# A change to a kernel

A Trainium2 kernel in Tile for eight cores. Each change is traced through the code before it is run; then its result is given, and at the end why.

## The inputs

From the reference program:

~~~python
kernel_name = 'mk_seq_postln_d1_jaxref_r4_78abd4'
~~~

The reference program's inputs, by name, type and shape, before any split over the cores:

~~~text
L0_attn_x: bfloat16 [8, 1024, 256]
L0_attn_c_attn_w: bfloat16 [768, 256]
L0_attn_c_attn_b: bfloat16 [768]
L0_attn_q2l_w: bfloat16 [32, 16]
L0_attn_q2l_b: bfloat16 [32]
L0_attn_kv2l_w: bfloat16 [32, 16]
L0_attn_kv2l_b: bfloat16 [32]
L0_attn_l2o_w: bfloat16 [16, 32]
L0_attn_l2o_b: bfloat16 [16]
L0_attn_wqk_w: bfloat16 [32, 32]
L0_attn_wqk_b: bfloat16 [32]
L0_attn_cproj_w: bfloat16 [256, 256]
L0_attn_cproj_b: bfloat16 [256]
L0_ffn_gate_w: bfloat16 [256, 8]
L0_ffn_w1: bfloat16 [8, 256, 512]
L0_ffn_b1: bfloat16 [8, 512]
L0_ffn_ln1_g: bfloat16 [8, 512]
L0_ffn_ln1_b: bfloat16 [8, 512]
L0_ffn_w2: bfloat16 [8, 512, 256]
L0_ffn_b2: bfloat16 [8, 256]
L0_ffn_ln_g: bfloat16 [256]
L0_ffn_ln_b: bfloat16 [256]
~~~

## The kernel

This version passes the check below. Lines that stand in the diff are not repeated here, as marked.

~~~python
import ml_dtypes
import numpy as np
# ... lines 3 to 9 stand in the diff
ALU = mybir.AluOpType
ACTF = mybir.ActivationFunctionType
AX = mybir.AxisListType
T, C, H, HD, L = 1024, 256, 16, 16, 32
NT = 8
E, DH = 8, 512
SCALE = L ** -0.5
# ... lines 17 to 24 stand in the diff
    ident = np.eye(128, dtype=np.float32)
    m16 = (p[:, None] // 16 == np.arange(8)[None, :]).astype(np.float32)
    m32 = (p[:, None] // 32 == np.arange(4)[None, :]).astype(np.float32)
    R = np.zeros((32, 32), np.float32)
    for i in range(16):
        R[2 * i, 2 * i + 1] = -1.0
        R[2 * i + 1, 2 * i] = 1.0
    Rbd = np.kron(np.eye(4, dtype=np.float32), R)
    rep4 = np.zeros((128, 128), np.float32)
    rep4[:32] = np.tile(np.eye(32, dtype=np.float32), (1, 4))
    sel = np.zeros((128, 8, 128), np.float32)
    for e in range(8):
# ... lines 37 to 43 stand in the diff
    sin = np.repeat(np.sin(fr), 2, -1).T
    cs = np.stack([np.tile(cos, (4, 1)), np.tile(sin, (4, 1))], 1).astype(bf)
    return small, cs
def kernel(tc, ins, outs):
    nc = tc.nc
    out = outs[0]
    V, S, PE, G, SY = nc.vector, nc.scalar, nc.tensor, nc.gpsimd, nc.sync
    g = lambda n: (lambda t: t[tuple(slice(None) for _ in t.shape)])(ins["L0_" + n])
    small_np, cs_np = _tables()
# ... lines 53 to 64 stand in the diff
        def mps(shape, dt=F32, name="m"):
            return ps_m.tile(shape, dt, name=name, tag="m")
        xt = cst.tile([128, NT, C], BF, name="xt")
        xsrc = g("attn_x")[0].rearrange("(t p) c -> p t c", p=128)
        tab = cst.tile([128, NS], BF, name="tab")
        cw = cst.tile([128, 6, C], BF, name="cw")
        SY.dma_start(out=tab[:], in_=small_d[:, :])
        SY.dma_start(out=cw[:], in_=g("attn_c_attn_w").rearrange("(c p) k -> p c k", p=128))
        SY.dma_start(out=xt[:, 0:2, :], in_=xsrc[:, 0:2, :])
        q2l = cst.tile([32, 16], BF, name="q2l")
        kv2l = cst.tile([32, 16], BF, name="kv2l")
        l2o = cst.tile([16, 32], BF, name="l2o")
        wqk = cst.tile([32, 32], BF, name="wqk")
        S.dma_start(out=q2l[:], in_=g("attn_q2l_w")[:, :])
        S.dma_start(out=kv2l[:], in_=g("attn_kv2l_w")[:, :])
        S.dma_start(out=l2o[:], in_=g("attn_l2o_w")[:, :])
        S.dma_start(out=wqk[:], in_=g("attn_wqk_w")[:, :])
        cs = cst.tile([128, 2, T], BF, name="cs")
        S.dma_start(out=cs[:], in_=cs_d[:, :, :])
        cb = cst.tile([128, 6], BF, name="cb")
        colb = cst.tile([32, 4], BF, name="colb")
        with nc.allow_non_contiguous_dma(reason="small bias columns"):
            G.dma_start(out=cb[:], in_=g("attn_c_attn_b").rearrange("(c p) -> p c", p=128))
            for k, n in enumerate(["attn_q2l_b", "attn_kv2l_b", "attn_wqk_b"]):
                G.dma_start(out=colb[:, k:k + 1], in_=g(n).unsqueeze(1))
            G.dma_start(out=colb[0:16, 3:4], in_=g("attn_l2o_b").unsqueeze(1))
        SY.dma_start(out=xt[:, 2:8, :], in_=xsrc[:, 2:8, :])
        cpw = cst.tile([128, 2, C], BF, name="cpw")
        SY.dma_start(out=cpw[:], in_=g("attn_cproj_w").rearrange("(c p) k -> p c k", p=128))
        rows = cst.tile([128, C], BF, name="rows")
        V.memset(rows[:], 0.0)
# ... lines 96 to 120 stand in the diff
        m32 = tab[:, o:o + 4]; o += 4
# ... lines 122 to 130 stand in the diff
                            in1=mask.unsqueeze(2).to_broadcast([128, n, w]), op=ALU.mult)
            return t
        def rep_transpose(src, rows_, width, reps, name):
            r = wk.tile([rows_, reps, width], BF, name="rp" + name, tag="rp")
            V.tensor_copy(out=r[:], in_=src.unsqueeze(1).to_broadcast([rows_, reps, width]))
            p = mps([reps * width, rows_], BF, name="rt" + name)
            PE.transpose(p[:], r[:].rearrange("p a b -> p (a b)"), ident[0:rows_, 0:rows_])
            return p, r
        pq, _ = rep_transpose(q2l[:], 32, 16, 8, "q")
        bdq = blockdiag(pq[:], 8, 32, m16, "bdq")
        pk, kvrep = rep_transpose(kv2l[:], 32, 16, 8, "k")
        bdk = blockdiag(pk[:], 8, 32, m16, "bdk")
        pr = mps([32, 16])
        PE.matmul(pr[:], lhsT=RT[0:32, :], rhs=kv2l[:], start=True, stop=True)
        kv2lR = cst.tile([32, 16], BF, name="kv2lR")
        V.tensor_copy(out=kv2lR[:], in_=pr[:])
        pkr, _ = rep_transpose(kv2lR[:], 32, 16, 8, "kr")
        bdkR = blockdiag(pkr[:], 8, 32, m16, "bdkR")
        pw, _ = rep_transpose(wqk[:], 32, 32, 4, "w")
        wbd = blockdiag(pw[:], 4, 32, m32, "wbd")
        wbd2 = wbd[:].rearrange("p a b -> p (a b)")
        pwr = mps([128, 128])
        PE.matmul(pwr[:], lhsT=Rbd, rhs=wbd2, start=True, stop=True)
        wbdR = cst.tile([128, 128], BF, name="wbdR")
        V.tensor_copy(out=wbdR[:], in_=pwr[:])
        pl = mps([32, 16], BF)
        PE.transpose(pl[:], l2o[:], ident[0:16, 0:16])
        l2oT = cst.tile([32, 16], BF, name="l2oT")
        V.tensor_copy(out=l2oT[:], in_=pl[:])
        l2oTr = cst.tile([32, 8, 16], BF, name="l2oTr")
        V.tensor_copy(out=l2oTr[:], in_=l2oT[:].unsqueeze(1).to_broadcast([32, 8, 16]))
        kvrep2 = cst.tile([32, 8, 16], BF, name="kvrep2")
        V.tensor_copy(out=kvrep2[:], in_=kv2l[:].unsqueeze(1).to_broadcast([32, 8, 16]))
        pM = mps([128, 16])
        PE.matmul(pM[:], lhsT=kvrep2[:].rearrange("p a b -> p (a b)"), rhs=l2oT[:], start=True, stop=True)
        bdM = blockdiag(pM[:], 8, 16, m16, "bdM")
        bdM2 = bdM[:].rearrange("p a b -> p (a b)")
        bias = cst.tile([128, 3, 4], F32, name="bias")
        for which, bd, rc0, colk in ((0, bdq, 0, 0), (1, bdk, 2, 1), (2, bdkR, 2, 1)):
            pb = mps([128, 4])
            bd2 = bd[:].rearrange("p a b -> p (a b)")
            if which == 2:
                prb = mps([32, 1])
                PE.matmul(prb[:], lhsT=RT[0:32, :], rhs=colb[:, 1:2], start=True, stop=True)
                rb = cst.tile([32, 1], BF, name="rb")
                V.tensor_copy(out=rb[:], in_=prb[:])
                bcol = rb[:]
            else:
                bcol = colb[:, colk:colk + 1]
            for grp in range(4):
                PE.matmul(pb[:, grp:grp + 1], lhsT=bd2[:, (grp % 2) * 128:(grp % 2) * 128 + 128],
                          rhs=cb[:, rc0 + grp // 2:rc0 + grp // 2 + 1], start=True, stop=False, skip_group_check=True)
                PE.matmul(pb[:, grp:grp + 1], lhsT=rep4[0:32, :], rhs=bcol, start=False, stop=True, skip_group_check=True)
            V.tensor_copy(out=bias[:, which, :], in_=pb[:])
        bwq = cst.tile([128, 1], F32, name="bwq")
        pbw = mps([128, 1])
        PE.matmul(pbw[:], lhsT=rep4[0:32, :], rhs=colb[:, 2:3], start=True, stop=True)
        V.tensor_copy(out=bwq[:], in_=pbw[:])
        rep16 = cst.tile([16, 8, 16], BF, name="rep16")
        V.tensor_copy(out=rep16[:], in_=ident[0:16, 0:16].unsqueeze(1).to_broadcast([16, 8, 16]))
        pcy = mps([128, 2])
        for rc in range(2):
            PE.matmul(pcy[:, rc:rc + 1], lhsT=bdM2, rhs=cb[:, 4 + rc:5 + rc], start=True, stop=False, skip_group_check=True)
            PE.matmul(pcy[:, rc:rc + 1], lhsT=l2oTr[:].rearrange("p a b -> p (a b)"), rhs=colb[:, 1:2], start=False, stop=False, skip_group_check=True)
            PE.matmul(pcy[:, rc:rc + 1], lhsT=rep16[:].rearrange("p a b -> p (a b)"), rhs=colb[0:16, 3:4], start=False, stop=True, skip_group_check=True)
        cy = cst.tile([128, 2], F32, name="cy")
        V.tensor_copy(out=cy[:], in_=pcy[:])
        cyb = cst.tile([128, 2, 128], BF, name="cyb")
        V.tensor_copy(out=cyb[:], in_=cy[:].unsqueeze(2).to_broadcast([128, 2, 128]))
        cpT = cst.tile([128, 2, C], BF, name="cpT")
        for ic in range(2):
            pt = mps([128, C], BF)
            for oc in range(2):
                PE.transpose(pt[:, oc * 128:oc * 128 + 128], cpw[:, oc, ic * 128:ic * 128 + 128], ident)
            V.tensor_copy(out=cpT[:, ic, :], in_=pt[:])
# ... lines 206 to 212 stand in the diff
        for nm, bd, rc0 in (("q", bdq, 0), ("k", bdk, 2), ("r", bdkR, 2)):
            A[nm] = cst.tile([128, 2, 512], BF, name="A" + nm)
            for ic in range(2):
                pa = ps_s.tile([128, 512], F32, name="pa", tag="s")
                for rc in range(2):
                    PE.matmul(pa[:, rc * 256:rc * 256 + 256], lhsT=cw[:, rc0 + rc, ic * 128:ic * 128 + 128],
                              rhs=bd[:].rearrange("p a b -> p (a b)"), start=True, stop=True, skip_group_check=True)
                S.copy(out=A[nm][:, ic, :], in_=pa[:])
        Mv = cst.tile([128, 2, 256], BF, name="Mv")
        for ic in range(2):
            pa = ps_s.tile([128, 256], F32, name="pa", tag="s")
            for rc in range(2):
# ... lines 225 to 231 stand in the diff
        G.memset(qz[:].rearrange("p a b c d -> p (a b c d)"), 0.0)
        V.memset(va[:, :, :, 16:17], 1.0)
        def project(t0, n):
            N = n * 128
            ts = slice(t0 * 128, t0 * 128 + N)
            for ic in range(2):
                p = mps([128, N], BF)
                for k in range(n):
                    PE.transpose(p[:, k * 128:k * 128 + 128], xt[:, t0 + k, ic * 128:ic * 128 + 128], ident)
                V.tensor_copy(out=xT[:, ic, ts], in_=p[:])
            for grp in range(4):
                gs = slice(grp * 128, grp * 128 + 128)
                prods = {}
                for nm in ("q", "k", "r"):
                    p = mps([128, N])
                    for ic in range(2):
                        PE.matmul(p[:], lhsT=A[nm][:, ic, gs], rhs=xT[:, ic, ts], start=(ic == 0), stop=(ic == 1))
                    prods[nm] = p
                    if nm == "q":
                        qc = wk.tile([128, N], BF, name="qc", tag="qc")
                        qs = wk.tile([128, N], BF, name="qs", tag="qs")
                        V.scalar_tensor_tensor(out=qc[:], in0=p[:], scalar=bias[:, 0, grp:grp + 1], in1=cs[:, 0, ts], op0=ALU.add, op1=ALU.mult)
                        V.scalar_tensor_tensor(out=qs[:], in0=p[:], scalar=bias[:, 0, grp:grp + 1], in1=cs[:, 1, ts], op0=ALU.add, op1=ALU.mult)
                    else:
                        ci = 0 if nm == "k" else 1
                        kc = wk.tile([128, N], BF, name="kc" + nm, tag="kc" + nm)
                        V.scalar_tensor_tensor(out=kc[:], in0=p[:], scalar=bias[:, 1 + ci, grp:grp + 1], in1=cs[:, ci, ts], op0=ALU.add, op1=ALU.mult)
                        prods[nm] = kc
                G.tensor_tensor(out=kT[:, grp, ts], in0=prods["k"][:], in1=prods["r"][:], op=ALU.add)
                pf = mps([128, N])
                PE.matmul(pf[:], lhsT=wbd2, rhs=qc[:], start=True, stop=False)
                PE.matmul(pf[:], lhsT=wbdR[:], rhs=qs[:], start=False, stop=True)
                qf = wk.tile([128, N], BF, name="qf", tag="qf")
                V.tensor_scalar(out=qf[:], in0=pf[:], scalar1=bwq[:, 0:1], scalar2=None, op0=ALU.add)
                for r in range(4):
                    eng = V if r < 2 else G
                    eng.tensor_copy(out=qz[32 * r:32 * r + 32, grp, t0:t0 + n, r, :],
                                    in_=qf[32 * r:32 * r + 32, :].rearrange("p (a b) -> p a b", a=n))
            for k in range(n):
                p = mps([128, 256])
                for ic in range(2):
# ... lines 273 to 295 stand in the diff
            for j in range(i + 1):
                for u in range(2):
                    ps = ps_s.tile([128, 2, 512], F32, name="ps", tag="s")
                    for c in range(2):
                        grp = 2 * u + c
                        PE.matmul(ps[:, c, :], lhsT=kT[:, grp, j * 128:j * 128 + 128],
                                  rhs=qz[:, grp, i].rearrange("p a b -> p (a b)"), start=True, stop=True)
                    P = pp.tile([128, 8, 128], BF, name="P", tag="P")
                    S.activation(out=P[:], in_=ps[:].rearrange("p c (a b) -> p (c a) b", a=4), func=ACTF.Exp, scale=SCALE, bias=shiftc[:, 0:1])
                    if j == i:
                        G.affine_select(out=P[:], in_=P[:], pattern=[[0, 8], [1, 128]], compare_op=ALU.is_ge,
                                        fill=0.0, base=0, channel_multiplier=-1)
                    for k in range(8):
                        h = 8 * u + k
                        PE.matmul(O[:, h * VW:h * VW + VW], lhsT=P[:, k, :], rhs=va[:, j, h, :],
# ... lines 311 to 319 stand in the diff
            y = wk.tile([128, H, HD], BF, name="y", tag="y")
            V.tensor_tensor(out=y[:], in0=O3[:, :, 0:16], in1=rl[:].unsqueeze(2).to_broadcast([128, H, HD]), op=ALU.mult)
            y2 = y[:].rearrange("p h d -> p (h d)")
            pt = mps([128, 2, 128], BF)
            for fc in range(2):
                PE.transpose(pt[:, fc, :], y2[:, fc * 128:fc * 128 + 128], ident)
            yT = wk.tile([128, 2, 128], BF, name="yT", tag="yT")
            V.tensor_copy(out=yT[:], in_=pt[:])
            pz = mps([128, C])
            for fc in range(2):
                PE.matmul(pz[:], lhsT=yT[:, fc, :], rhs=cpT[:, fc, :], start=(fc == 0), stop=(fc == 1))
            xc = wk.tile([128, C], F32, name="xc", tag="xc")
            G.tensor_tensor(out=xc[:], in0=xt[:, i, :], in1=crow[:], op=ALU.add)
            r = wk.tile([128, C], F32, name="r", tag="r")
# ... lines 334 to 357 stand in the diff
            V.max_index(out=i8[:], in_max=m8[:], in_values=lg[:])
            fi = wk.tile([128, 2], F32, name="fi", tag="fi")
            V.tensor_copy(out=fi[:], in_=i8[:, 0:2])
# ... lines 361 to 429 stand in the diff
            cc.wait_inc(recv, 16, acquire=[every[:]])
        for r in range(8):
            SY.dma_start(out=out[r].rearrange("(t p) c -> p t c", p=128), in_=every[:, r, :].rearrange("p (t c) -> p t c", t=NT))
~~~

## The check

Each version is built for the chip and then run in the instruction-level simulator with its race detector on. The run must end, and the outputs must be finite and agree with the reference within bounds. A version can fail by a data race, a semaphore race, a deadlock, NaN or inf, wrong values, a read of memory that it has not written, or a refusal by the build. The simulator fills memory that was never written with NaN and refuses most reads of bytes that still belong to an earlier tile. Tile gives a tile its slot at its first write; tiles of one tag take their slots in the order in which the code first writes them, while other ready work may be reordered; a deadlock over slots is found when the kernel is built.

## Change 1, to the kernel above

~~~diff
--- before.py
+++ after.py
@@ -3,7 +3,6 @@
 import concourse.bass as bass
 import concourse.tile as tile
 from concourse import mybir
-from concourse.kernels.custom_comms.mesh import tile_mesh_allgather_device
 BF = mybir.dt.bfloat16
 F32 = mybir.dt.float32
 U32 = mybir.dt.uint32
@@ -17,8 +16,15 @@
 SHIFT = 20.0
 EPS = 1e-5
 VW = 17
+CHUNKS = ((0, 1, 2, 3, 4, 5, 6, 7),)
+R8 = ("core_a", "core_b", "hbm")
 def input_shard_spec():
-    return {"L0_attn_x": (("core_a", "core_b", "hbm"), None, None)}
+    return {
+        "L0_attn_x": (R8, None, None),
+        "L0_ffn_w1": (R8, None, None),
+        "L0_ffn_b1": (R8, None),
+        "L0_ffn_ln1_g": (R8, None),
+    }
 def _tables():
     bf = ml_dtypes.bfloat16
     p = np.arange(128)
@@ -37,7 +43,13 @@
         sel[e, e, :] = 1.0
     RT = np.zeros((128, 32), np.float32)
     RT[:32] = R.T
-    small = np.concatenate([ident, m16, m32, Rbd, rep4, RT, sel.reshape(128, -1)], 1).astype(bf)
+    tri = (p[:, None] < p[None, :]).astype(np.float32)
+    on = np.ones((128, 128), np.float32)
+    neg0 = np.zeros((128, 128), np.float32)
+    neg0[0] = -1.0 / 256
+    sel1 = np.zeros((128, 128), np.float32)
+    sel1[1] = 1.0
+    small = np.concatenate([ident, m16, m32, Rbd, rep4, RT, sel[:, 0], tri, on, on / 256, neg0, sel1], 1).astype(bf)
     inv = 1.0 / 10000.0 ** (np.arange(0, L, 2, dtype=np.float32) / L)
     fr = np.outer(np.arange(T, dtype=np.float32), inv)
     cos = np.repeat(np.cos(fr), 2, -1).T
@@ -53,12 +65,11 @@
     small_d = nc.inline_tensor(small_np, "smalltab")
     cs_d = nc.inline_tensor(cs_np, "cstab")
     NS = small_np.shape[1]
-    cp = tc.alloc_tile_pool(name="cp", bufs=1) if False else None
     from contextlib import ExitStack
     with ExitStack() as st:
         cst = st.enter_context(tc.sbuf_pool(name="cst", bufs=1))
         wk = st.enter_context(tc.sbuf_pool(name="wk", bufs=2))
-        pp = st.enter_context(tc.sbuf_pool(name="pp", bufs=4))
+        pp = st.enter_context(tc.sbuf_pool(name="pp", bufs=3))
         ps_s = st.enter_context(tc.psum_pool(name="ps_s", bufs=2))
         ps_o = st.enter_context(tc.psum_pool(name="ps_o", bufs=2))
         ps_m = st.enter_context(tc.psum_pool(name="ps_m", bufs=2))
@@ -96,25 +107,23 @@
         G.dma_start(out=rows[0:1, :], in_=g("attn_cproj_b").unsqueeze(0))
         gw = cst.tile([128, 2, E], BF, name="gw")
         G.dma_start(out=gw[:], in_=g("ffn_gate_w").rearrange("(c p) e -> p c e", p=128))
-        w1 = cst.tile([128, E, 2, DH], BF, name="w1")
+        w1 = cst.tile([128, 2, DH], BF, name="w1")
+        g1 = cst.tile([128, DH], BF, name="g1")
+        b1 = cst.tile([1, DH], BF, name="b1")
         w2 = cst.tile([128, E, 4, C], BF, name="w2")
-        b1 = cst.tile([128, DH], BF, name="b1")
-        b2 = cst.tile([128, C], BF, name="b2")
-        V.memset(b1[:], 0.0)
-        V.memset(b2[:], 0.0)
-        G.dma_start(out=b1[0:8, :], in_=g("ffn_b1")[:, :])
-        G.dma_start(out=b2[0:8, :], in_=g("ffn_b2")[:, :])
-        g1 = cst.tile([128, E, DH], BF, name="g1")
         be1 = cst.tile([128, E, DH], BF, name="be1")
         gf = cst.tile([128, C], BF, name="gf")
         bfi = cst.tile([128, C], BF, name="bfi")
-        G.dma_start(out=g1[:], in_=g("ffn_ln1_g").flatten().partition_broadcast(128).rearrange("p (e h) -> p e h", e=E))
-        G.dma_start(out=be1[:], in_=g("ffn_ln1_b").flatten().partition_broadcast(128).rearrange("p (e h) -> p e h", e=E))
-        G.dma_start(out=gf[:], in_=g("ffn_ln_g").partition_broadcast(128))
-        G.dma_start(out=bfi[:], in_=g("ffn_ln_b").partition_broadcast(128))
+        SY.dma_start(out=w1[:], in_=g("ffn_w1")[0].rearrange("(c p) h -> p c h", p=128))
+        SY.dma_start(out=g1[:], in_=g("ffn_ln1_g")[0].partition_broadcast(128))
+        SY.dma_start(out=b1[:], in_=g("ffn_b1"))
+        V.memset(be1[:], 0.0)
         for e in range(E):
-            SY.dma_start(out=w1[:, e], in_=g("ffn_w1")[e].rearrange("(c p) h -> p c h", p=128))
             SY.dma_start(out=w2[:, e], in_=g("ffn_w2")[e].rearrange("(c p) d -> p c d", p=128))
+        SY.dma_start(out=be1[1:2, :, 0:C], in_=g("ffn_b2").unsqueeze(0))
+        SY.dma_start(out=be1[0:1], in_=g("ffn_ln1_b").unsqueeze(0))
+        SY.dma_start(out=gf[:], in_=g("ffn_ln_g").partition_broadcast(128))
+        SY.dma_start(out=bfi[:], in_=g("ffn_ln_b").partition_broadcast(128))
         o = 0
         ident = tab[:, 0:128]; o = 128
         m16 = tab[:, o:o + 8]; o += 8
@@ -122,9 +131,58 @@
         Rbd = tab[:, o:o + 128]; o += 128
         rep4 = tab[:, o:o + 128]; o += 128
         RT = tab[:, o:o + 32]; o += 32
-        sel = tab[:, o:o + 1024].rearrange("p (e k) -> p e k", e=8)
+        sel0 = tab[:, o:o + 128]; o += 128
+        tri = tab[:, o:o + 128]; o += 128
+        ones = tab[:, o:o + 128]; o += 128
+        ones256 = tab[:, o:o + 128]; o += 128
+        neg0 = tab[:, o:o + 128]; o += 128
+        sel1 = tab[:, o:o + 128]; o += 128
         neghalf = cst.tile([128, 1], F32, name="neghalf")
         V.memset(neghalf[:], -0.5)
+        def prep_expert():
+            wmine = cst.tile([128, 1408], BF, name="wmine")
+            wc = cst.tile([128, 2, DH], BF, name="wc")
+            b1p = cst.tile([128, DH], BF, name="b1p")
+            V.memset(b1p[:], 0.0)
+            for k in range(3):
+                src = b1[:] if k == 2 else w1[:, k, :]
+                n = 1 if k == 2 else 128
+                dst = b1p[0:1, :] if k == 2 else wc[:, k, :]
+                sm = wk.tile([128, 1], F32, name="sm", tag="sm")
+                V.tensor_reduce(out=sm[0:n], in_=src, op=ALU.add, axis=AX.X)
+                mn = wk.tile([128, 1], F32, name="mn", tag="mn")
+                V.tensor_scalar(out=mn[0:n], in0=sm[0:n], scalar1=1.0 / DH, scalar2=None, op0=ALU.mult)
+                V.tensor_scalar(out=dst, in0=src, scalar1=mn[0:n, 0:1], scalar2=None, op0=ALU.subtract)
+            pr_ = mps([128, DH])
+            PE.matmul(pr_[:], lhsT=ones256, rhs=wc[:, 0, :], start=True, stop=False)
+            PE.matmul(pr_[:], lhsT=ones256, rhs=wc[:, 1, :], start=False, stop=False)
+            PE.matmul(pr_[:], lhsT=neg0, rhs=b1p[:], start=False, stop=True)
+            wp = cst.tile([128, 2, DH], BF, name="wp")
+            for k in range(2):
+                V.scalar_tensor_tensor(out=wp[:, k, :], in0=pr_[:], scalar=-1.0, in1=wc[:, k, :], op0=ALU.mult, op1=ALU.add)
+                G.tensor_tensor(out=wmine[:, k * DH:k * DH + DH], in0=wp[:, k, :], in1=g1[:], op=ALU.mult)
+            pT = mps([128, 4, C], BF)
+            for hc in range(4):
+                for k in range(2):
+                    PE.transpose(pT[:, hc, k * 128:k * 128 + 128], wp[:, k, hc * 128:hc * 128 + 128], ident)
+            wpT = cst.tile([128, 4, C], BF, name="wpT", tag="wc")
+            V.tensor_copy(out=wpT[:], in_=pT[:])
+            pG = mps([128, 3, 128])
+            for hc in range(4):
+                PE.matmul(pG[:, 0:2, :].rearrange("p a b -> p (a b)"), lhsT=wpT[:, hc, 0:128], rhs=wpT[:, hc, :],
+                          start=(hc == 0), stop=(hc == 3), skip_group_check=True)
+            for hc in range(4):
+                PE.matmul(pG[:, 2, :], lhsT=wpT[:, hc, 128:256], rhs=wpT[:, hc, 128:256],
+                          start=False, stop=(hc == 3), skip_group_check=True)
+            V.tensor_scalar(out=wmine[:, 1024:1152], in0=pG[:, 0, :], scalar1=1.0 / DH, scalar2=None, op0=ALU.mult)
+            V.tensor_scalar(out=wmine[:, 1152:1280], in0=pG[:, 1, :], scalar1=2.0 / DH, scalar2=None, op0=ALU.mult)
+            V.tensor_scalar(out=wmine[:, 1280:1408], in0=pG[:, 2, :], scalar1=1.0 / DH, scalar2=None, op0=ALU.mult)
+            wall = cst.tile([128, 8, 1408], BF, name="wall")
+            with tc.collective(replica_groups=[list(range(8))], shared_outs=[wall[:]], sems=1) as cc:
+                (recv,) = cc.sems
+                cc.remote_dma_broadcast_einops(wall[:], wmine[:], remote_sem=recv, repeat="R p f -> S p R f")
+                cc.wait_inc(recv, 16, acquire=[wall[:]])
+            return wall
         def blockdiag(src_rep, n, w, mask, name):
             t = cst.tile([128, n, w], BF, name=name)
             V.tensor_tensor(out=t[:], in0=src_rep.unsqueeze(1).to_broadcast([128, n, w]),
@@ -206,7 +264,7 @@
         pcr = mps([128, C])
         PE.matmul(pcr[:], lhsT=cyb[:, 0, :], rhs=cpT[:, 0, :], start=True, stop=False)
         PE.matmul(pcr[:], lhsT=cyb[:, 1, :], rhs=cpT[:, 1, :], start=False, stop=False)
-        PE.matmul(pcr[:], lhsT=sel[:, 0, :], rhs=rows[:], start=False, stop=True)
+        PE.matmul(pcr[:], lhsT=sel0, rhs=rows[:], start=False, stop=True)
         crow = cst.tile([128, C], F32, name="crow")
         V.tensor_copy(out=crow[:], in_=pcr[:])
         A = {}
@@ -225,7 +283,7 @@
                 PE.matmul(pa[:, rc * 128:rc * 128 + 128], lhsT=cw[:, 4 + rc, ic * 128:ic * 128 + 128], rhs=bdM2,
                           start=True, stop=True, skip_group_check=True)
             S.copy(out=Mv[:, ic, :], in_=pa[:])
-        xT = cst.tile([128, 2, T], BF, name="xT")
+        xT = cst.tile([128, 2, T], BF, name="xT", tag="xTm")
         kT = cst.tile([128, 4, T], BF, name="kT")
         qz = cst.tile([128, 4, NT, 4, 128], BF, name="qz", tag="big")
         va = cst.tile([128, NT, H, VW], BF, name="va")
@@ -273,23 +331,42 @@
                     PE.matmul(p[:], lhsT=xT[:, ic, (t0 + k) * 128:(t0 + k + 1) * 128], rhs=Mv[:, ic, :], start=(ic == 0), stop=(ic == 1))
                 V.tensor_copy(out=va[:, t0 + k, :, 0:16], in_=p[:].rearrange("p (h d) -> p h d", h=H))
         x1 = cst.tile([128, NT, C], F32, name="x1")
-        x1T = cst.tile([128, 2, T], BF, name="x1T")
-        cmb = cst.tile([128, NT, 128], BF, name="cmb")
-        cmbf = cst.tile([128, NT, E], F32, name="cmbf")
-        V.memset(cmb[:], 0.0)
+        x1b = cst.tile([128, NT, C], F32, name="x1b")
+        shiftc = cst.tile([128, 1], F32, name="shiftc")
+        V.memset(shiftc[:], -SHIFT)
+        ebase = cst.tile([128, 1], F32, name="ebase")
+        V.memset(ebase[:], float(np.e))
         iota8 = cst.tile([128, 8], F32, name="iota8")
-        for k in range(8):
-            V.memset(iota8[:, k:k + 1], float(k))
+        G.iota(iota8[:], pattern=[[1, 8]], base=0, channel_multiplier=0, allow_small_or_imprecise_dtypes=True)
+        iotam = cst.tile([128, 24], F32, name="iotam")
+        G.iota(iotam[:], pattern=[[1, 24]], base=0, channel_multiplier=0, allow_small_or_imprecise_dtypes=True)
+        thr = cst.tile([128, 8], F32, name="thr")
+        G.iota(thr[:], pattern=[[128, 8]], base=0, channel_multiplier=0, allow_small_or_imprecise_dtypes=True)
+        lem = cst.tile([128, 8, 8], F32, name="lem")
+        V.tensor_tensor(out=lem[:], in0=iota8[:].unsqueeze(1).to_broadcast([128, 8, 8]),
+                        in1=iota8[:].unsqueeze(2).to_broadcast([128, 8, 8]), op=ALU.is_le)
+        wgt = cst.tile([128, NT, 2], F32, name="wgt")
+        ohs = cst.tile([128, NT, 2, 8], F32, name="ohs")
+        psel = cst.tile([128, NT, 2], F32, name="psel")
+        runs = cst.tile([128, len(CHUNKS), 8], BF, name="runs")
+        V.memset(runs[:], 0.0)
+        pgs = mps([128, E])
+        for fc in range(2):
+            PE.matmul(pgs[:], lhsT=ones, rhs=gw[:, fc, :], start=(fc == 0), stop=(fc == 1))
+        gsum = cst.tile([128, E], F32, name="gsum")
+        V.tensor_copy(out=gsum[:], in_=pgs[:])
+        def rstd(var, n, name):
+            ve = wk.tile([128, n], F32, name="ve" + name, tag="ve" + name)
+            G.tensor_scalar(out=ve[:], in0=var, scalar1=EPS, scalar2=None, op0=ALU.add)
+            rs = wk.tile([128, n], F32, name="rs" + name, tag="rs" + name)
+            G.tensor_tensor(out=rs[:], in0=ve[:], in1=neghalf[:].to_broadcast([128, n]), op=ALU.pow)
+            return rs
         def layernorm_stats(src, name):
             stt = wk.tile([128, 6], F32, name="st" + name, tag="st")
             mv = wk.tile([128, 2], F32, name="mv" + name, tag="mv")
             V.bn_stats(out=stt[:], in_=src)
             V.bn_aggr(out=mv[:], in_=stt[:])
-            ve = wk.tile([128, 1], F32, name="ve" + name, tag="ve")
-            G.tensor_scalar(out=ve[:], in0=mv[:, 1:2], scalar1=EPS, scalar2=None, op0=ALU.add)
-            rs = wk.tile([128, 1], F32, name="rs" + name, tag="rs")
-            G.tensor_tensor(out=rs[:], in0=ve[:], in1=neghalf[:], op=ALU.pow)
-            return mv, rs
+            return mv, rstd(mv[:, 1:2], 1, name)
         def attention(i):
             O = ps_o.tile([128, H * VW], F32, name="O", tag="o")
             first = True
@@ -311,9 +388,9 @@
                                   start=first, stop=(j == i), skip_group_check=True)
                         first = False
             return O
-        shiftc = cst.tile([128, 1], F32, name="shiftc")
-        V.memset(shiftc[:], -SHIFT)
-        def post(i, O):
+        def post(i, O, wall):
+            ci = [c for c, ch in enumerate(CHUNKS) if i in ch][0]
+            cap = 128 * len(CHUNKS[ci])
             O3 = O[:].rearrange("p (h d) -> p h d", h=H)
             rl = wk.tile([128, H], F32, name="rl", tag="rl")
             V.reciprocal(out=rl[:], in_=O3[:, :, 16])
@@ -334,24 +411,23 @@
             V.tensor_tensor(out=r[:], in0=pz[:], in1=xc[:], op=ALU.add)
             mv, rs = layernorm_stats(r[:], "a")
             V.tensor_scalar(out=x1[:, i, :], in0=r[:], scalar1=mv[:, 0:1], scalar2=rs[:, 0:1], op0=ALU.subtract, op1=ALU.mult)
-            xb = wk.tile([128, C], BF, name="xb", tag="xb")
-            V.tensor_copy(out=xb[:], in_=x1[:, i, :])
+            G.tensor_tensor(out=x1b[:, i, :], in0=x1[:, i, :], in1=bfi[:], op=ALU.add)
+            xh = wk.tile([128, C], BF, name="xh", tag="xh")
+            V.tensor_scalar(out=xh[:], in0=x1[:, i, :], scalar1=1.0, scalar2=None, op0=ALU.add)
             xlo = wk.tile([128, C], BF, name="xlo", tag="xlo")
-            V.tensor_tensor(out=xlo[:], in0=x1[:, i, :], in1=xb[:], op=ALU.subtract)
+            V.scalar_tensor_tensor(out=xlo[:], in0=x1[:, i, :], scalar=1.0, in1=xh[:], op0=ALU.add, op1=ALU.subtract)
             pt2 = mps([128, 2, 2, 128], BF)
             for fc in range(2):
-                PE.transpose(pt2[:, 0, fc, :], xb[:, fc * 128:fc * 128 + 128], ident)
+                PE.transpose(pt2[:, 0, fc, :], xh[:, fc * 128:fc * 128 + 128], ident)
                 PE.transpose(pt2[:, 1, fc, :], xlo[:, fc * 128:fc * 128 + 128], ident)
-            V.tensor_copy(out=x1T[:, :, i * 128:i * 128 + 128], in_=pt2[:, 0])
-            xlT = wk.tile([128, 2, 128], BF, name="xlT", tag="xlT")
-            V.tensor_copy(out=xlT[:], in_=pt2[:, 1])
+            xhT = wk.tile([128, 2, 2, 128], BF, name="xhT", tag="xhT")
+            V.tensor_copy(out=xhT[:], in_=pt2[:])
             pg = mps([128, E])
-            for fc in range(2):
-                PE.matmul(pg[:], lhsT=x1T[:, fc, i * 128:i * 128 + 128], rhs=gw[:, fc, :], start=(fc == 0), stop=False)
-            for fc in range(2):
-                PE.matmul(pg[:], lhsT=xlT[:, fc, :], rhs=gw[:, fc, :], start=False, stop=(fc == 1))
+            for lo in range(2):
+                for fc in range(2):
+                    PE.matmul(pg[:], lhsT=xhT[:, lo, fc, :], rhs=gw[:, fc, :], start=(lo + fc == 0), stop=(lo + fc == 2))
             lg = wk.tile([128, E], F32, name="lg", tag="lg")
-            V.tensor_copy(out=lg[:], in_=pg[:])
+            V.tensor_tensor(out=lg[:], in0=pg[:], in1=gsum[:], op=ALU.subtract)
             m8 = wk.tile([128, 8], F32, name="m8", tag="m8")
             i8 = wk.tile([128, 8], U32, name="i8", tag="i8")
             V.max(out=m8[:], in_=lg[:])
@@ -361,69 +437,155 @@
             nd = wk.tile([128, 1], F32, name="nd", tag="nd")
             V.tensor_tensor(out=nd[:], in0=m8[:, 1:2], in1=m8[:, 0:1], op=ALU.subtract)
             ex = wk.tile([128, 1], F32, name="ex", tag="ex")
-            S.activation(out=ex[:], in_=nd[:], func=ACTF.Exp)
-            w = wk.tile([128, 2], F32, name="w", tag="w")
+            G.tensor_tensor(out=ex[:], in0=ebase[:], in1=nd[:], op=ALU.pow)
             dn = wk.tile([128, 1], F32, name="dn", tag="dn")
             V.tensor_scalar(out=dn[:], in0=ex[:], scalar1=1.0, scalar2=None, op0=ALU.add)
-            V.reciprocal(out=w[:, 0:1], in_=dn[:])
-            V.tensor_tensor(out=w[:, 1:2], in0=ex[:], in1=w[:, 0:1], op=ALU.mult)
-            oh = wk.tile([128, E], F32, name="oh", tag="oh")
-            V.tensor_scalar(out=oh[:], in0=iota8[:], scalar1=fi[:, 0:1], scalar2=w[:, 0:1], op0=ALU.is_equal, op1=ALU.mult)
-            oh2 = wk.tile([128, E], F32, name="oh2", tag="oh2")
-            V.tensor_scalar(out=oh2[:], in0=iota8[:], scalar1=fi[:, 1:2], scalar2=w[:, 1:2], op0=ALU.is_equal, op1=ALU.mult)
-            V.tensor_tensor(out=cmbf[:, i, :], in0=oh[:], in1=oh2[:], op=ALU.add)
-            V.tensor_copy(out=cmb[:, i, 0:8], in_=cmbf[:, i, :])
+            V.reciprocal(out=wgt[:, i, 0:1], in_=dn[:])
+            V.tensor_tensor(out=wgt[:, i, 1:2], in0=ex[:], in1=wgt[:, i, 0:1], op=ALU.mult)
+            for k in range(2):
+                V.tensor_scalar(out=ohs[:, i, k, :], in0=iota8[:], scalar1=fi[:, k:k + 1], scalar2=None, op0=ALU.is_equal)
+            oh = wk.tile([128, E], BF, name="oh", tag="oh")
+            V.tensor_tensor(out=oh[:], in0=ohs[:, i, 0, :], in1=ohs[:, i, 1, :], op=ALU.add)
+            pv = mps([128, 16], name="pv")
+            PE.matmul(pv[:, 8:16], lhsT=tri, rhs=oh[:], start=True, stop=False, skip_group_check=True)
+            PE.matmul(pv[:, 8:16], lhsT=ones, rhs=runs[:, ci, :], start=False, stop=False, skip_group_check=True)
+            V.tensor_tensor(out=runs[:, ci, :], in0=runs[:, ci, :], in1=oh[:], op=ALU.add)
+            for ep in range(4):
+                pu = mps([128, 2, 2, 128], name="pu")
+                for k in range(2):
+                    gm = wall[:, 2 * ep + k, 1024:1408].rearrange("p (a b) -> p a b", a=3)
+                    PE.matmul(pu[:, k, 0, :], lhsT=gm[:, 0, :], rhs=xhT[:, 0, 0, :], start=(k == 0), stop=True, skip_group_check=True)
+                    PE.matmul(pu[:, k, 1, :], lhsT=gm[:, 1, :], rhs=xhT[:, 0, 0, :], start=False, stop=False, skip_group_check=True)
+                    PE.matmul(pu[:, k, 1, :], lhsT=gm[:, 2, :], rhs=xhT[:, 0, 1, :], start=False, stop=True, skip_group_check=True)
+                prod = wk.tile([128, 2, 2, 128], BF, name="prod", tag="prod")
+                V.tensor_tensor(out=prod[:], in0=pu[:], in1=xhT[:, 0].unsqueeze(1).to_broadcast([128, 2, 2, 128]), op=ALU.mult)
+                for k in range(2):
+                    for fc in range(2):
+                        PE.matmul(pv[:, 2 * ep + k:2 * ep + k + 1], lhsT=prod[:, k, fc, :], rhs=ones[:, 0:1],
+                                  start=False, stop=True, skip_group_check=True)
+            pvs = wk.tile([128, 16], F32, name="pvs", tag="pvs")
+            V.tensor_copy(out=pvs[:], in_=pv[:])
+            sel = wk.tile([128, 2, 2, 8], F32, name="sel", tag="sel")
+            V.tensor_tensor(out=sel[:], in0=pvs[:].rearrange("p (a b) -> p a b", a=2).unsqueeze(1).to_broadcast([128, 2, 2, 8]),
+                            in1=ohs[:, i].unsqueeze(2).to_broadcast([128, 2, 2, 8]), op=ALU.mult)
+            vs = wk.tile([128, 2, 2], F32, name="vs", tag="vs")
+            V.tensor_reduce(out=vs[:], in_=sel[:], op=ALU.add, axis=AX.X)
+            V.tensor_copy(out=psel[:, i, :], in_=vs[:, :, 1])
+            slot = wk.tile([128, 2], U32, name="slot", tag="slot")
+            V.scalar_tensor_tensor(out=slot[:], in0=fi[:], scalar=float(cap), in1=vs[:, :, 1], op0=ALU.mult, op1=ALU.add)
+            rse = rstd(vs[:, :, 0], 2, "e")
+            for k in range(2):
+                xs = wk.tile([128, C], BF, name="xs", tag="xs%d" % k)
+                V.tensor_scalar(out=xs[:], in0=xh[:], scalar1=rse[:, k:k + 1], scalar2=None, op0=ALU.mult)
+                G.indirect_dma_start(out=xsd[ci][:], out_offset=bass.IndirectOffsetOnAxis(ap=slot[:, k:k + 1], axis=0),
+                                     in_=xs[:], in_offset=None)
+        xsd, yd = [], []
+        for c, ch in enumerate(CHUNKS):
+            xsd.append(tc.dram_tile([8 * 128 * len(ch), C], BF, name="xsd%d" % c))
+            yd.append(tc.dram_tile([(2 * len(ch) + 7) * 128, C], BF, name="yd%d" % c))
+        def route(ci):
+            ch = CHUNKS[ci]
+            n = len(ch)
+            cap, nm = 128 * n, 2 * n + 7
+            pcn = mps([128, 8], name="pcn")
+            PE.matmul(pcn[:], lhsT=ones, rhs=runs[:, ci, :], start=True, stop=True)
+            cnt = wk.tile([128, 8], F32, name="cnt", tag="cnt")
+            V.tensor_copy(out=cnt[:], in_=pcn[:])
+            gt = wk.tile([128, 8, n], F32, name="gt", tag="gt")
+            V.tensor_tensor(out=gt[:], in0=cnt[:].unsqueeze(2).to_broadcast([128, 8, n]),
+                            in1=thr[:, 0:n].unsqueeze(1).to_broadcast([128, 8, n]), op=ALU.is_gt)
+            nte = wk.tile([128, 8], F32, name="nte", tag="nte")
+            V.tensor_reduce(out=nte[:], in_=gt[:], op=ALU.add, axis=AX.X)
+            cm = wk.tile([128, 8, 8], F32, name="cm", tag="cm")
+            V.tensor_tensor(out=cm[:], in0=nte[:].unsqueeze(1).to_broadcast([128, 8, 8]), in1=lem[:], op=ALU.mult)
+            end = wk.tile([128, 8], F32, name="end", tag="end")
+            V.tensor_reduce(out=end[:], in_=cm[:], op=ALU.add, axis=AX.X)
+            past = wk.tile([128, 2, nm, 7], F32, name="past", tag="past")
+            V.tensor_tensor(out=past[:, 0], in0=iotam[:, 0:nm].unsqueeze(2).to_broadcast([128, nm, 7]),
+                            in1=end[:, 0:7].unsqueeze(1).to_broadcast([128, nm, 7]), op=ALU.is_ge)
+            gap = wk.tile([128, 8], F32, name="gap", tag="gap")
+            V.tensor_scalar(out=gap[:], in0=nte[:], scalar1=-128.0, scalar2=float(cap), op0=ALU.mult, op1=ALU.add)
+            V.tensor_tensor(out=past[:, 1], in0=past[:, 0], in1=gap[:, 0:7].unsqueeze(1).to_broadcast([128, nm, 7]), op=ALU.mult)
+            er = wk.tile([128, 2, nm], F32, name="er", tag="er")
+            V.tensor_reduce(out=er[:], in_=past[:], op=ALU.add, axis=AX.X)
+            V.scalar_tensor_tensor(out=er[:, 1, :], in0=iotam[:, 0:nm], scalar=128.0, in1=er[:, 1, :], op0=ALU.mult, op1=ALU.add)
+            eri = cst.tile([128, 2, nm], mybir.dt.int32, name="eri%d" % ci)
+            V.tensor_scalar(out=eri[:], in0=er[:], scalar1=float(8 * cap - 128), scalar2=None, op0=ALU.min)
+            start = wk.tile([128, 8], F32, name="start", tag="start")
+            V.tensor_tensor(out=start[:], in0=end[:], in1=nte[:], op=ALU.subtract)
+            sx = wk.tile([128, 2 * n, 8], F32, name="sx", tag="sx")
+            i0 = ch[0]
+            V.tensor_tensor(out=sx[:], in0=ohs[:, i0:i0 + n].rearrange("p a b c -> p (a b) c"),
+                            in1=start[:].unsqueeze(1).to_broadcast([128, 2 * n, 8]), op=ALU.mult)
+            so = wk.tile([128, 2 * n], F32, name="so", tag="so")
+            V.tensor_reduce(out=so[:], in_=sx[:], op=ALU.add, axis=AX.X)
+            gi = cst.tile([128, n, 2], U32, name="gi%d" % ci)
+            V.scalar_tensor_tensor(out=gi[:].rearrange("p a b -> p (a b)"), in0=so[:], scalar=128.0,
+                                   in1=psel[:, i0:i0 + n, :].rearrange("p a b -> p (a b)"), op0=ALU.mult, op1=ALU.add)
+            return eri, gi
+        def experts(ci, eri, wall):
+            ch = CHUNKS[ci]
+            n = len(ch)
+            cap, nm = 128 * n, 2 * n + 7
+            for m in range(nm):
+                row = SY.value_load(eri[0:1, 1, m:m + 1], min_val=0, max_val=8 * cap - 128)
+                ex = PE.value_load(eri[0:1, 0, m:m + 1], min_val=0, max_val=7)
+                xg = wk.tile([128, C], BF, name="xg", tag="xg", bufs=4)
+                SY.dma_start(out=xg[:], in_=xsd[ci][bass.ds(row, 128), :])
+                pt = mps([128, 2, 128], BF)
+                for fc in range(2):
+                    PE.transpose(pt[:, fc, :], xg[:, fc * 128:fc * 128 + 128], ident)
+                xgT = wk.tile([128, 2, 128], BF, name="xgT", tag="xgT", bufs=3)
+                V.tensor_copy(out=xgT[:], in_=pt[:])
+                ph = ps_s.tile([128, 4, 128], F32, name="ph", tag="s")
+                for hc in range(4):
+                    hs = slice(hc * 128, hc * 128 + 128)
+                    for fc in range(2):
+                        PE.matmul(ph[:, hc, :], lhsT=wall[:, bass.ds(ex, 1), fc * DH + hc * 128:fc * DH + hc * 128 + 128].rearrange("p a b -> p (a b)"),
+                                  rhs=xgT[:, fc, :], start=(hc + fc == 0), stop=False, skip_group_check=True)
+                    PE.matmul(ph[:, hc, :], lhsT=be1[:, bass.ds(ex, 1), hs].rearrange("p a b -> p (a b)"), rhs=sel0, start=False, stop=True, skip_group_check=True)
+                a = wk.tile([128, 4, 128], BF, name="a", tag="a", bufs=3)
+                S.activation(out=a[:], in_=ph[:], func=ACTF.Gelu)
+                py = ps_o.tile([128, C], F32, name="py", tag="o")
+                for hc in range(4):
+                    PE.matmul(py[:], lhsT=a[:, hc, :], rhs=w2[:, bass.ds(ex, 1), hc, :].rearrange("p a b -> p (a b)"), start=(hc == 0), stop=False)
+                PE.matmul(py[:], lhsT=sel1, rhs=be1[:, bass.ds(ex, 1), 0:C].rearrange("p a b -> p (a b)"), start=False, stop=True)
+                yo = wk.tile([128, C], BF, name="yo", tag="yo", bufs=3)
+                V.tensor_copy(out=yo[:], in_=py[:])
+                SY.dma_start(out=yd[ci][m * 128:m * 128 + 128, :], in_=yo[:])
+        mine = cst.tile([128, NT, C], BF, name="mine", tag="xTm")
+        every = cst.tile([128, 8, NT * C], BF, name="every", tag="big")
+        def combine(ci, gi):
+            for q, t in enumerate(CHUNKS[ci]):
+                ys = []
+                for k in range(2):
+                    yk = wk.tile([128, C], BF, name="yk", tag="yk%d" % k)
+                    G.indirect_dma_start(out=yk[:], out_offset=None, in_=yd[ci][:],
+                                         in_offset=bass.IndirectOffsetOnAxis(ap=gi[:, q, k:k + 1], axis=0))
+                    ys.append(yk)
+                acc = wk.tile([128, C], F32, name="acc", tag="acc")
+                V.scalar_tensor_tensor(out=acc[:], in0=ys[0][:], scalar=wgt[:, t, 0:1], in1=x1[:, t, :], op0=ALU.mult, op1=ALU.add)
+                V.scalar_tensor_tensor(out=acc[:], in0=ys[1][:], scalar=wgt[:, t, 1:2], in1=acc[:], op0=ALU.mult, op1=ALU.add)
+                mv, rs = layernorm_stats(acc[:], "f")
+                n1 = wk.tile([128, C], F32, name="n1", tag="n1")
+                V.scalar_tensor_tensor(out=n1[:], in0=acc[:], scalar=mv[:, 0:1], in1=gf[:], op0=ALU.subtract, op1=ALU.mult)
+                V.scalar_tensor_tensor(out=n1[:], in0=n1[:], scalar=rs[:, 0:1], in1=x1b[:, t, :], op0=ALU.mult, op1=ALU.add)
+                mv, rs = layernorm_stats(n1[:], "g")
+                V.tensor_scalar(out=mine[:, t, :], in0=n1[:], scalar1=mv[:, 0:1], scalar2=rs[:, 0:1], op0=ALU.subtract, op1=ALU.mult)
         project(0, 2)
+        wall = prep_expert()
         for i in range(0, 2):
-            post(i, attention(i))
+            post(i, attention(i), wall)
         project(2, 2)
         for i in range(2, 4):
-            post(i, attention(i))
+            post(i, attention(i), wall)
         project(4, 4)
         for i in range(4, 8):
-            post(i, attention(i))
-        mine = cst.tile([128, NT, C], BF, name="mine")
-        every = cst.tile([128, 8, NT * C], BF, name="every", tag="big")
-        acc = cst.tile([128, NT, C], F32, name="acc")
-        for t in range(NT):
-            tsl = slice(t * 128, t * 128 + 128)
-            pc = mps([128, 128], BF)
-            PE.transpose(pc[:], cmb[:, t, :], ident)
-            cT = wk.tile([128, 128], BF, name="cT", tag="cT")
-            V.tensor_copy(out=cT[:], in_=pc[:])
-            pa = mps([128, C])
-            PE.matmul(pa[:], lhsT=cT[:], rhs=b2[:], start=True, stop=True)
-            V.tensor_tensor(out=acc[:, t, :], in0=pa[:], in1=x1[:, t, :], op=ALU.add)
-            for e in range(E):
-                ph = ps_s.tile([128, DH], F32, name="ph", tag="s")
-                for ic in range(2):
-                    PE.matmul(ph[:], lhsT=x1T[:, ic, tsl], rhs=w1[:, e, ic, :], start=(ic == 0), stop=False)
-                PE.matmul(ph[:], lhsT=sel[:, e, :], rhs=b1[:], start=False, stop=True)
-                mv, rs = layernorm_stats(ph[:], "h")
-                z = wk.tile([128, DH], BF, name="z", tag="z")
-                V.tensor_scalar(out=z[:], in0=ph[:], scalar1=mv[:, 0:1], scalar2=rs[:, 0:1], op0=ALU.subtract, op1=ALU.mult)
-                V.tensor_tensor(out=z[:], in0=z[:], in1=g1[:, e, :], op=ALU.mult)
-                G.tensor_tensor(out=z[:], in0=z[:], in1=be1[:, e, :], op=ALU.add)
-                a = wk.tile([128, DH], BF, name="a", tag="a")
-                S.activation(out=a[:], in_=z[:], func=ACTF.Gelu)
-                pt = mps([128, 4, 128], BF)
-                for k in range(4):
-                    PE.transpose(pt[:, k, :], a[:, k * 128:k * 128 + 128], ident)
-                aT = wk.tile([128, 4, 128], BF, name="aT", tag="aT")
-                V.tensor_copy(out=aT[:], in_=pt[:])
-                py = ps_o.tile([128, C], F32, name="py", tag="o")
-                for k in range(4):
-                    PE.matmul(py[:], lhsT=aT[:, k, :], rhs=w2[:, e, k, :], start=(k == 0), stop=(k == 3))
-                V.scalar_tensor_tensor(out=acc[:, t, :], in0=py[:], scalar=cmbf[:, t, e:e + 1], in1=acc[:, t, :], op0=ALU.mult, op1=ALU.add)
-            mv, rs = layernorm_stats(acc[:, t, :], "f")
-            n1 = wk.tile([128, C], F32, name="n1", tag="n1")
-            V.tensor_scalar(out=n1[:], in0=acc[:, t, :], scalar1=mv[:, 0:1], scalar2=rs[:, 0:1], op0=ALU.subtract, op1=ALU.mult)
-            V.tensor_tensor(out=n1[:], in0=n1[:], in1=gf[:], op=ALU.mult)
-            V.tensor_tensor(out=n1[:], in0=n1[:], in1=bfi[:], op=ALU.add)
-            V.tensor_tensor(out=n1[:], in0=n1[:], in1=x1[:, t, :], op=ALU.add)
-            mv, rs = layernorm_stats(n1[:], "g")
-            V.tensor_scalar(out=mine[:, t, :], in0=n1[:], scalar1=mv[:, 0:1], scalar2=rs[:, 0:1], op0=ALU.subtract, op1=ALU.mult)
-        tile_mesh_allgather_device(tc, every[:], mine[:].rearrange("p t c -> p (t c)"), repeat="R p f -> S p R f", replica_groups=[list(range(8))]) if False else None
+            post(i, attention(i), wall)
+        for ci in range(len(CHUNKS)):
+            eri, gi = route(ci)
+            experts(ci, eri, wall)
+            combine(ci, gi)
         with tc.collective(replica_groups=[list(range(8))], shared_outs=[every[:]], sems=1) as cc:
             (recv,) = cc.sems
             cc.remote_dma_broadcast_einops(every[:], mine[:].rearrange("p t c -> p (t c)"), remote_sem=recv, repeat="R p f -> S p R f")
~~~

### Trace

1. Hunks in order.
 - Import removed. `CHUNKS` holds one chunk of eight tiles. The shard spec adds w1, b1 and ln1_g, one expert per core.
 - Tables: `sel` shrinks to `sel[:, 0]`; `tri`, `on`, `on / 256`, `neg0` and `sel1` are added.
 - Pools: `pp` goes from 4 to 3 buffers.
 - Loads: `w1`, `g1` and `b1` become per-expert. `be1` is zeroed, then gets ln1_b in row 0 and b2 in row 1.
 - `prep_expert` builds centred weights and Gram blocks and broadcasts `wmine` into `wall`.
 - `xT` takes tag `xTm`, later shared with `mine`.
 - Setup adds `iotam`, `thr`, `lem`, `runs`, `gsum` and `rstd`.
 - `post` gates, counts positions, computes variances through `wall`, and scatters scaled rows to the DRAM tile `xsd`.
 - `route`, `experts` and `combine` replace the dense expert loop. The final all-gather stays.

2. Tables and column order. The concatenation is ident 128, m16 8, m32 4, Rbd 128, rep4 128, RT 32, then six blocks of 128. The slices sel0, tri, ones, ones256, neg0, sel1 are taken in that order. `sel[0, 0, :] = 1`, so sel0 has ones in row 0, as the crow matmul needs. The names and bytes match.

3. Does `be1` mix its two rows? `be1[:, ex, hs]` times `sel0` picks row 0, which is ln1_b. `sel1` times `be1[:, ex, 0:C]` picks row 1, which is b2. `V.memset(be1[:], 0.0)` writes all other rows, so no unwritten bytes enter these products.

4. `prep_expert` arithmetic. `wc` has its row mean removed. `pr_` holds (column sum − b)/256, and `wp = wc - pr_`. With xh = x1 + 1 and x1 summing to zero over 256 channels, xh·wp = x1·wc + b. The algebra holds up to bf16 rounding.

5. PSUM banks there: `pr_` 2048 B, `pT` 4·256·2 = 2048 B, `pG` 1536 B, one bank each. In `pG`, `start=(hc == 0)` clears the whole bank before columns 256..383 are touched. Those columns then use `start=False`: the first write finds clear bits and overwrites, and the next three add. This agrees with the Trainium skill's PSUM page on clearing bits per bank and quadrant. `wpT` shares tag `wc`; the readers of `wc` (`pr_` matmuls and `wp`) precede its first write, so the slot comes free.

6. `wall` collective: `wmine` columns 0..1023, 1024..1151, 1152..1279 and 1280..1407 are all written before the broadcast. `cc.wait_inc(recv, 16, acquire=[wall[:]])` is the wait for its readers. The form equals that of the final gather, but `wall` has its own untagged slot, so it replaces no live tile.

7. `post`, tag `m` with two slots: `pv` stays open while four `pu` tiles pass. Could it lock? `pv` takes one slot, and `pu` for ep=0 the other; `prod` ends the latter's use. The scheduler allocates from a free pool, so ep=1..3 use the freed slot. `pvs` then ends `pv`.

8. `pv` bits: the `tri` matmul with `start=True` clears the bank and sets columns 8..15. Column 2ep+k is first written with fc=0 into clear bits, and fc=1 adds. `pu`: k=0's first matmul starts the bank, and the other three quarters overwrite first. The quarter [k,1] then adds its second product. Variance is x0G00x0 + x1(2G01ᵀx0 + G11x1), as intended.

9. Gate: logits are xh·gw + xlo·gw − gsum. `stop=(lo + fc == 2)` is true only on the last matmul. ex = e^nd replaces Exp, with two SBUF operands on G. `runs` in bf16 reaches at most 8 per partition, which is exact.

10. Slots: cap = 1024, slot = expert·1024 + position, at most 8191, and `xsd` has 8192 rows. A token's two experts differ, so rows are unique. Each of the 8 tiles scatters 2·128 rows: 2048 rows written in total, out of 8192.

11. `route`: `nte` is ceil(count/128). `end` is its inclusive sum. nm = 23 = 16 + 7, the greatest possible sum of ceilings. The row for tile m is cap·e + 128(m − start_e), clamped to 8064; expert is at most 7. Indices stay in bounds, and `gi` = 128·start + position matches `yd` row order.

12. `experts`, first trips: `SY.dma_start(out=xg[:], in_=xsd[ci][bass.ds(row, 128), :])` reads 128 rows regardless of count. Who writes them? Only the scatter in `post`. Take expert 0 with 250 rows: m=0 reads rows 0..127, all written; m=1 reads 128..255, where 250..255 have no writer.

13. Could every read be covered? The 23 tiles read 23·128 = 2944 row positions, while only 2048 rows are ever written. Even if all counts were multiples of 128, sum nte would be 16, and trips m=16..22 would read past expert 7's used tiles (up to the clamp). With expert 7 holding 256 rows, m=16 reads rows 7168+256 onward. Only with counts making 23 used tiles are there no trailing trips, and then most last tiles are partial. So some unwritten row is read on every routing, unless clamped trailing tiles revisit a wholly written tile at 8064 because expert 7 is full. Even then, other experts would need exact multiples.

14. Does any line close it? `xsd.append(tc.dram_tile(...))` is followed by no memset or fill. Every line naming `xsd` is in the diff. Nothing initialises the tile.

15. Consequence: those bytes are NaN by the check's rule. `PE.transpose(pt[...], xg[...], ident)` takes them in. The Trainium skill's TensorE page gives a transpose as in.T @ identity, where NaN·0 could reach other tokens of that tile; whether transpose mode isolates columns is not stated. Isolated or not, the bad columns go on through `ph`, Gelu, `py` and `yd`. `combine` gathers only real rows, so the output could stay finite only under isolation and without any objection to the read itself.

16. Remaining places. `mine` on `xTm`: 4096 B against `xT`'s 4096 B, last read in `project(4, 4)`. `every` reuses `qz`'s 32768 B as earlier. `ph` uses 2 KiB of a 4 KiB slot, one `start` on its bank. `combine` folds gf, bfi and x1 into the same sum. SBUF: the large removals (about 49 KB) nearly offset the additions (about 60 KB); a rough sum near 200 KB stays below 208 KiB.

17. Weighing: the Gram, PSUM, indexing and slot places close. The `xsd` read of unwritten rows is practically certain for the routed counts and has no closing line. It comes before any NaN it may spread. The forecast is a read of never-written memory, with visible NaN the nearest alternative label, and a pass only if padding rows are tolerated and isolated.

Verdict before the run: it reads memory that it has not written, or goes out of bounds (chance of passing: 30 in 100).

### Result

The version produced NaN or inf.

~~~text
concourse.bass_interp.WorkerFailure: Worker process crashed during simulation: 1 (exit code 1), 2 (exit code 1), 3 (exit code 1), 4 (exit code 1), 5 (exit code 1), 6 (exit code 1), 7 (exit code 1), 8 (exit code 1)
Worker 1 raised bass_rust.NonfiniteError: xsd0_347 has 7936 nan elements, 24.21875%
(The other workers' errors are in this exception's `raised`, and on stderr.)
~~~

## Trying a fix

Steps 12 to 14 found it. The 7936 NaN elements are 31 rows of 256, or 24.21875% of the 128 × 256 read by `xg`: 97 rows scattered, 31 not. Worker 1 names `xsd0_347`. Zeroing `xsd` before the scatters covers partial and trailing tiles alike.

~~~diff
--- before.py
+++ after.py
@@ -483,4 +483,6 @@
         for c, ch in enumerate(CHUNKS):
             xsd.append(tc.dram_tile([8 * 128 * len(ch), C], BF, name="xsd%d" % c))
+            SY.dma_start(out=xsd[c][:].rearrange("(p a) c -> p (a c)", p=128),
+                         in_=qz[:].rearrange("p a b c d -> p (a b c d)")[:, 0:8 * len(ch) * C])
             yd.append(tc.dram_tile([(2 * len(ch) + 7) * 128, C], BF, name="yd%d" % c))
         def route(ci):
~~~

The fill moves 16384 zeros per partition, 8192 rows in all, out of `qz` after its memset and before `project(0, 2)`. It needs no new SBUF. Tile orders the later `qz` writes and the scatters after it. `yd` is written whole, so the gathers stay finite. Left over: the rearranged DRAM view being refused, a hidden race, or bf16 error in the Gram variances. A pass is likelier than not. Chance of passing: 77 in 100.

The patched version passed the check.

The pass confirms that the unwritten rows of `xsd` were the fault and that no second one hid behind it in this check; the patched version was not run on a chip. The patch cures it: each row is defined before the scatters. It adds an order: the `qz` writes of `project(0, 2)` wait until the fill has read `qz`.

## Why change 1 failed

The rule is the check's: memory that was never written holds NaN, and the simulator stopped at the DRAM tile itself, so no spread into an output is shown. Before the change there was no scatter: the dense loop read `x1T`, which the eight `post` calls wrote in full.

On a chip, finite leftover bytes would stay in rows that nobody gathers, so only the checker objects.

The trace in hindsight. Steps 12 to 14 decided it and hold: the fixed 128-row read, the 2048 written rows against 2944 read positions, and no fill after `dram_tile`. The forecast label in step 17 and the verdict missed, since the run was recorded as NaN or inf, which step 17 held as the nearest alternative. The patched version passes, so the rough space sum in step 16 is no longer open. Step 15's doubt, whether the transpose isolates bad rows, remains open: the message names `xsd`, and the patched version feeds the transpose no NaN. Step 12's 250 rows were only an example.

To carry over. When a change scatters rows into a DRAM tile, a data-dependent number to each region, and reads it back in fixed blocks, compare the rows written with the rows read in each block, and look for a fill of the padding before the first read.
